# A change to a kernel

A Trainium2 kernel in raw Bass. Each change is traced through the code before it is run; then its result is given, and at the end why.

## The inputs

The reference program's inputs, by name, type and shape:

~~~text
x: float32 [3327, 128]
adj: float32 [3327, 3327]
L0_gnn_W: float32 [128, 128]
L0_gnn_b: float32 [128]
L1_gnn_cmt_weight: float32 [4096, 1]
L1_gnn_W: float32 [128, 128]
L1_gnn_a1: float32 [128, 1]
L1_gnn_a2: float32 [128, 1]
L2_gnn_node_weight: float32 [256, 128]
L2_gnn_node_bias: float32 [128]
L2_gnn_edge_weight: float32 [128, 128]
L2_gnn_edge_bias: float32 [128]
L3_gnn_gat_W: float32 [3, 128, 128]
L3_gnn_gat_a: float32 [3, 256, 1]
L3_gnn_edge_Wih: float32 [384, 128]
L3_gnn_edge_Whh: float32 [384, 128]
L3_gnn_edge_bih: float32 [384]
L3_gnn_edge_bhh: float32 [384]
L3_gnn_node_Wih: float32 [384, 128]
L3_gnn_node_Whh: float32 [384, 128]
L3_gnn_node_bih: float32 [384]
L3_gnn_node_bhh: float32 [384]
~~~

## The kernel

This version passes the check below. Parts that the changes do not touch are left out, as marked.

~~~python
from contextlib import ExitStack
import concourse.bass as bass
from concourse import mybir
from concourse.alu_op_type import AluOpType as ALU
ACT = mybir.ActivationFunctionType
AX = mybir.AxisListType
F32, BF16, F16, F8, I8, I32 = (mybir.dt.float32, mybir.dt.bfloat16, mybir.dt.float16, mybir.dt.float8e4,
                               mybir.dt.int8, mybir.dt.int32)
N, F = 3327, 128
P = 128
TILES = -(-N // P)
NP = TILES * P
GROUPS = TILES // 2
GW = 2 * P
CHUNKS = GROUPS
CW = 2 * GW
TURNED = 6
PLAIN = TILES - TURNED
# ... lines 19 to 25 stand in the diff
FAR = -1e30
MAX_WIDTH = 512
# ... lines 28 to 34 stand in the diff
WINDOWS = 14
HW_ = HEADS * WINDOWS
ROUND64 = 1.5 * 2.0 ** 23
SPAN = 40.0
def program(nc, d, out):
    ctx = ExitStack()
    with ctx:
        def sb(name, shape, dt=F32):
            return ctx.enter_context(nc.sbuf_tensor(name, shape, dt))
        def sem(name):
            return ctx.enter_context(nc.semaphore(name))
        x = sb("x", [P, TILES, F])
        y = sb("y", [P, TILES, F])
        xT = sb("xT", [P, NP])
        es = sb("es", [P, TILES, F])
        es_flat = es[:].rearrange("p t f -> p (t f)")
        shared = sb("shared", [P, NP])
        ring = sb("ring", [P, CHUNKS, CW])
        ring_flat = ring[:].rearrange("p c w -> p (c w)")
        arena = sb("arena", [P, TILES * NP // 4])
        def piece(space, at, width):
            return space[:, at:at + width]
        pos8 = arena[:].bitcast(F8).rearrange("p (t n) -> p t n", t=TILES)
        E = [piece(arena, k * NP, NP) for k in range(3)]
        rows = [piece(arena, 3 * NP, NP), piece(ring_flat, 0, NP), piece(ring_flat, NP, NP)]
        half_ = lambda space, k: space[:, k * NP // 2:(k + 1) * NP // 2].bitcast(BF16)
# ... lines 61 to 67 stand in the diff
        mbc_general = [piece(arena, k * NP, NP) for k in (3, 4)]
        turned_general = piece(arena, 5 * NP, NP)
# ... lines 70 to 72 left out
        WH_END = TILES * P // 2
        oh = piece(shared, WH_END, TILES * HW_ // 2).bitcast(BF16).rearrange("p (q c) -> p q c", c=WINDOWS)
# ... lines 75 to 90 stand in the diff
        gscr, g6 = (piece(bench, k * 6 * TILES, 6 * TILES).rearrange("p (t r) -> p t r", r=6) for k in range(2))
        hb = sb("hb", [P, 2, F])
        ident = sb("ident", [P, P])
        nid = sb("nid", [P, P])
        ones = sb("ones", [P, P])
        selE4 = sb("selE4", [P, 4, 2 * HEADS])
        selE = sb("selE", [P, 2 * HEADS])
        lone = sb("lone", [P, 1])
        others = sb("others", [P, 1])
        W1x = sb("W1x", [P, F + 1])
        W0 = sb("W0", [P, F])
        W1 = sb("W1", [P, F])
        ub_flat = ub[:].rearrange("p a n -> p (a n)")
        W1T = piece(ub_flat, 0, F)
        gWT = piece(ub_flat, F, HEADS * F).rearrange("p (k f) -> p k f", k=HEADS)
# ... lines 106 to 113 stand in the diff
        epsc = sb("epsc", [P, 1])
        padded = hb[:, 1, 0:64]
# ... lines 116 to 118 left out
        gru = sb("gru", [P, 4, G3])
        gb = sb("gb", [P, 2, 4, F])
# ... lines 121 to 125 left out
        rs, sd, D, dg, mn, fin, less_gap, rz = (cols[:, k, :] for k in range(8))
# ... lines 127 to 132 left out
        fm = few[:, 10:12]
        fr = sb("fr", [2, 4])
        row = sb("row", [1, 4])
        flag = sb("flag", [1, 4], I32)
# ... lines 137 to 150 left out
        ps = ctx.enter_context(nc.psum_tensor("ps", [P, 8, MAX_WIDTH], F32))
# ... lines 152 to 156 left out
        def Z0(par):
            return ps[:, (7, 0)[par], 0:GW].rearrange("p (a f) -> p a f", a=2)
        def GT(par):
            return ps[:, 4 + 2 * par:6 + 2 * par, :]
        V_kept = nc.dram_tensor("V_kept", [P, NP], F32, kind="Internal").ap()
# ... lines 162 to 191 stand in the diff
        root = sem("root")
        sd_done = sem("sd_done")
        D_done = sem("D_done")
        xs_done = sem("xs_done")
# ... lines 196 to 207 left out
        scored = sem("scored")
        scores_out = sem("scores_out")
# ... lines 210 to 217 stand in the diff
        exp1_part = sem("exp1_part")
        q1_part = sem("q1_part")
# ... lines 220 to 309 left out
        late_spaces = [one_space, LateCell(shared[:, NP // 2:NP // 2 + 8 * F], one_space),
                       LateCell(es_flat[:, 16 * F:24 * F], one_space)]
# ... lines 312 to 346 stand in the diff
        RP_ACT, FIRST = 5, 4
# ... lines 348 to 370 left out
        def either(eng, section, which, ready=None):
# ... lines 372 to 380 left out
        def ge(eng, s, value):
            if not isinstance(value, int) or value > 0:
                eng.wait_ge(s, value)
# ... lines 384 to 399 left out
        def _(sp):
            early = [(dst, d[name]) for dst, name in ((W0[:], "W0"), (W1[:], "W1"), (W1T, "W1T"), (a1, "a12"))]
# ... lines 402 to 404 left out
            for e in range(2):
                late += [(gb[:, e, 1:4].rearrange("p a f -> p (a f)"), d["gbi"][e:e + 1].to_broadcast([P, G3])),
# ... lines 407 to 445 stand in the diff
                sp.dma_start(dst, src).then_inc(late_in, 16)
            def layer2(general):
                if general:
                    for t in range(TILES):
# ... lines 450 to 454 left out
                        sp.dma_start(EL[0], d["adj"][t // 2, :, t % 2]).then_inc(gl_in, 16)
# ... lines 456 to 528 left out
        def _(pool):
# ... lines 530 to 594 left out
            def heads(general):
                if general:
                    return
                for n in range(HEADS * TILES):
                    t = n % TILES
                    pool.wait_ge(row_in[n % 3], (n // 3 + 1) * 16)
                    cut = row_at(n)[:, t * P:(t + 1) * P]
                    g_.tensor_tensor(cut, cut, nid[:], ALU.mult).then_inc(row_cut, 1)
            either(pool, heads, 2)
            for g in range(GROUPS):
                w = three_spaces[g % 3]
                pool.wait_ge(n_done, GROUPS + g + 1)
                g_.tensor_tensor(w.hm, x[:, 2 * g:2 * g + 2], w.n, ALU.subtract).then_inc(hm_done, 1)
        @block.scalar
        def _(act):
            A_ = nc.scalar.activation
            def copy_u(g):
                act.wait_ge(last_block, g // 2 + 1)
                ge(act, z_done, 2 + g - 1)
                A_(ub[:, g % 2, 0:GW], ps_flat[:, g * GW:(g + 1) * GW], ACT.Copy).then_inc(u_out, 1)
# ... lines 615 to 619 left out
            def roots(n, lo, hi):
                act.wait_ge(mv_done, n + 1)
                A_(std[:, lo:hi], var[:, lo:hi], ACT.Sqrt, bias=epsc[:], scale=1 / F).then_inc(root, 1)
            def turn_copy(n, b, bank, sums=None):
                o_, w = BLOCKS[b]
                act.wait_ge(turned, n + 1)
                if sums is None:
                    A_(xT[:, o_:o_ + w], ps[:, bank, 0:w], ACT.Copy).then_inc(xT_done, 1)
                    return
                real = min(w, N - o_)
                op = A_(xT[:, o_:o_ + real], ps[:, bank, 0:real], ACT.Copy, accum_out=sums[:, b:b + 1])
# ... lines 631 to 658 stand in the diff
                    dot(g - 3)
# ... lines 660 to 663 left out
            def row_scores(b):
                o_, w = BLOCKS[b]
                act.wait_ge(f1_done, b + 1)
                A_(rp[:, o_:o_ + w], ps[:, b, 0:w], ACT.Relu, bias=spans[:, 0:1]).then_inc(rp_done, 1)
            for b in range(NB):
                turn_copy(b, b, TURN1[b], xs7)
                if b == 2:
                    act.wait_ge(small, GAP_READY)
# ... lines 672 to 677 left out
            def layer2(general):
                if general:
                    for b, (o_, w) in enumerate(BLOCKS):
                        act.wait_ge(gl_mm, b + 1)
                        A_(shared[:, o_:o_ + w], ps[:, b, 0:w], ACT.Copy).then_inc(gl_bc, 1)
# ... lines 683 to 844 left out
            def node():
# ... lines 846 to 852 left out
                for g in range(GROUPS):
                    act.wait_ge(u7_done, g + 1)
                    ge(act, g3_done, GROUPS + g - 1)
                    A_(ub[:, g % 2, 0:GW], NU(g % 2), ACT.Copy, scale=1.0 / HEADS).then_inc(u7_out, 1)
# ... lines 857 to 864 left out
                act.wait_ge(small, OUT_READY)
                for t in range(OUT_VE, TILES):
                    A_(x[:, t], y[:, t], ACT.Identity, scale=rstd[:, t:t + 1], bias=diff[:, t:t + 1]).then_inc(x_rest, 1)
# ... lines 868 to 872 left out
        def _(pe):
            mm = nc.tensor.matmul
            pe.sem_inc(z_done, 2)
            pe.wait_ge(consts, CONSTS)
# ... lines 877 to 886 stand in the diff
                for tt in range(2):
                    last = mm(Z(par)[:, tt], lhsT=ub[:, par, tt * P:(tt + 1) * P], rhs=w, start=True, stop=True)
                last.then_inc(z_done, 1)
            def turn(first, before, banks):
                for b, (o_, w) in enumerate(BLOCKS):
                    pe.wait_ge(x_done, first + (o_ + w) // P)
                    if b >= len(banks):
                        pe.wait_ge(xT_done, before + b + 1 - len(banks))
# ... lines 895 to 949 stand in the diff
            keep_busy(3, xT[:, 0:MAX_WIDTH], 5)
            def spread_f1(b):
                o_, w = BLOCKS[b]
                pe.wait_ge(xT_done, b + 1)
                mm(ps[:, b, 0:w], lhsT=w12[:, 0:1].to_broadcast([P, P]), rhs=xT[:, o_:o_ + w], start=True, stop=True).then_inc(f1_done, 1)
            for b, (o_, w) in enumerate(BLOCKS):
# ... lines 956 to 958 left out
                for q in range(w // P):
                    last = nc.tensor.transpose(ps[:, TURN1[b], q * P:(q + 1) * P], x[:, o_ // P + q], ident[:])
# ... lines 961 to 970 stand in the diff
            def layer2(general):
                if general:
                    pe.wait_ge(gl_pre, 1)
                    mm(ps[:, 7, 0:P], lhsT=ones[:], rhs=hb[:, 0], start=True, stop=True).then_inc(gl_row, 1)
# ... lines 975 to 1028 left out
            def heads_vectors():
                pe.wait_ge(late_in, W_LATE)
# ... lines 1031 to 1037 stand in the diff
                        pe.wait_ge(u2_out, b + 1)
                        if negative:
                            pe.wait_ge(un_out, b + 1)
                        if b == 0:
                            pe.wait_ge(z_out, 2 + 2 * GROUPS)
                            pe.wait_ge(small, V6_READY)
                        ge(pe, z2_out, b - 1)
                        parts = [(ub, 0), (upb, 1)] + ([(unb, 2)] if negative else [])
                        for tt, t in enumerate(tiles_of(b)):
                            for k, (u, w) in enumerate(parts):
                                last = mm(ps[:, 6 + b % 2, tt * P:(tt + 1) * P], lhsT=u[:, b % 2, tt * P:(tt + 1) * P],
                                          rhs=W2[:, w], start=(k == 0), stop=(k == len(parts) - 1))
                        last.then_inc(z2_done, 1)
                    for n, b, t, o_, w in chunks():
# ... lines 1052 to 1063 left out
                        first, final = t == 0, t == TILES - 1
# ... lines 1065 to 1255 left out
                def node():
                    def node_gates(g):
# ... lines 1258 to 1264 left out
                        for tt in range(2):
# ... lines 1266 to 1269 left out
                            last = mm(gt[:, F:4 * F], lhsT=ut, rhs=gru[:, 2], start=False, stop=True)
                        last.then_inc(g3_done, 1)
                    for g in range(GROUPS):
# ... lines 1273 to 1275 left out
                        for tt in range(2):
                            last = nc.tensor.transpose(NU(g % 2)[:, tt * P:(tt + 1) * P], es[:, g * 2 + tt], ident[:])
# ... lines 1278 to 1297 left out
        def _(ve):
            v = nc.vector
            steps = [0]
            def step(ins):
                ins.then_inc(small, 1)
                steps[0] += 1
                ve.wait_ge(small, steps[0])
            ve.sem_inc(z_out, 2)
            step(v.memset(epsc[:], EPS))
# ... lines 1307 to 1313 stand in the diff
                step(v.tensor_tensor(W1x[:, 0:F], W1[:], ps[:, 7, P:2 * P], ALU.subtract))
# ... lines 1315 to 1321 stand in the diff
                step(v.tensor_tensor(gru[:, 3], gru[:, 3], ps[:, 6, P:P + G3], ALU.subtract))
                check(steps[0], V6_READY)
# ... lines 1324 to 1328 left out
                step(v.tensor_scalar(state_weights[:, G3:], state_weights[:, G3:], lone[:], None, ALU.mult))
                step(v.tensor_scalar(others[:], lone[:], -1.0, 1.0, ALU.mult, ALU.add))
# ... lines 1331 to 1337 stand in the diff
                step(v.tensor_scalar(w2_sum, w2_sum, -1.0, None, ALU.mult))
            def tile(a, t):
                return a[:, bass.ds(t, 1)].rearrange("p o f -> p (o f)")
            def column(a, t):
# ... lines 1342 to 1412 stand in the diff
                    op = v.bn_stats(stats[:, 2 * g + tt], y[:, 2 * g + tt])
# ... lines 1414 to 1434 left out
            def split_x(c):
                cut = slice(2 * c, 2 * c + 2)
                ve.wait_ge(x_done, TILES + 2 * c + 2)
                v.tensor_copy(x16[:, cut, 0], x[:, cut]).then_inc(x16_done, 1)
                ve.wait_ge(x16_done, 2 * c + 1)
                v.tensor_tensor(x16[:, cut, 1], x[:, cut], x16[:, cut, 0], ALU.subtract).then_inc(x16_done, 1)
            def column_scores(t):
# ... lines 1442 to 1448 left out
                    step(v.tensor_scalar(nf2, f2, -1.0, None, ALU.mult))
                if t == 5:
# ... lines 1451 to 1463 stand in the diff
                    v.tensor_scalar(flag[0:1, 1:2], row[0:1, 2:3], SPAN, None, ALU.is_le)
                    v.scalar_tensor_tensor(flag[0:1, BOTH:BOTH + 1], row[0:1, 2:3], SPAN, flag[0:1, 0:1], ALU.is_le,
                                           ALU.min).then_inc(flag_ready, 1)
# ... lines 1467 to 1955 left out
                node()
            either(ve, heads_and_node, 2)
# ... lines 1958 to 1963 stand in the diff
FR_READY = 21
# ... lines 1965 to 1980 left out
def kernel(**inputs):
# ... lines 1982 to 1987 left out
    adj = np.pad(get("adj"), ((0, pad), (0, pad)))
    adjT = adj.T
# ... lines 1990 to 1992 left out
    arrays = {
# ... lines 1994 to 1999 stand in the diff
        "W1": get("L1_gnn_W"),
# ... lines 2001 to 2019 left out
~~~

## The check

Each version is built for the chip and then run in the instruction-level simulator with its race detector on. The run must end, and the outputs must be finite and agree with the reference within bounds. A version can fail by a data race, a semaphore race, a deadlock, NaN or inf, wrong values, a read of memory that it has not written, or a refusal by the build. The simulator fills memory that was never written with NaN and refuses most reads of bytes that still belong to an earlier tile.

## Change 1, to the kernel above

~~~diff
--- before.py
+++ after.py
@@ -19,7 +19,9 @@
 SC = TURNED * P
 MC = NP - SC
 PITCH = NP // 4
-NAT_STEPS = 24
+STRIP_TILES = TURNED
+TAIL = 3
+LAST_STEPS = TILES - TAIL
 HEADS = 3
 ALPHA = 0.2
 EPS = 1e-5
@@ -28,7 +30,6 @@
 BLOCKS = [(o, min(MAX_WIDTH, NP - o)) for o in range(0, NP, MAX_WIDTH)]
 NB = len(BLOCKS)
 BT = MAX_WIDTH // P
-HALF = 3 * MAX_WIDTH
 G3 = 3 * F
 VR = 6 * HEADS
 WIN = 128.0
@@ -61,7 +62,9 @@
         tops = [half_(shared, 0), half_(arena, 8), half_(arena, 9)]
         below = [half_(arena, 10 + k) for k in range(3)]
         UT = shared
-        nat = [shared[:], es_flat, xT[:], y[:].rearrange("p t f -> p (t f)")]
+        nat = [shared[:], xT[:]]
+        y_flat = y[:].rearrange("p t f -> p (t f)")
+        S = piece(y_flat, 0, MC)
         turned_tile = [piece(ring_flat, 0, NP), piece(ring_flat, NP, NP)]
         EL = [es_flat, turned_tile[1], turned_tile[0], shared[:]]
         rp = xT
@@ -75,16 +78,16 @@
         WS = WH_END + TILES * HW_ // 2
         T3, tw, dl, a0 = (piece(shared, WS + k * BT * HW_, BT * HW_) for k in range(4))
         ub = sb("ub", [P, 2, MAX_WIDTH])
-        thrown = sb("thrown", [P, NP])
+        spare = sb("spare", [P, MC + MC // 2])
+        trash = piece(spare, MC, MC // 2).bitcast(BF16)
         upb = piece(es_flat, 0, 2 * MAX_WIDTH).rearrange("p (a n) -> p a n", a=2)
         unb = piece(es_flat, 16 * F, 2 * MAX_WIDTH).rearrange("p (a n) -> p a n", a=2)
         binned = unb
         bench = sb("bench", [P, 4 * GW])
         stage = piece(bench, 2 * GW, 2 * GW).rearrange("p (a n) -> p a n", a=2)
-        w2_diag = piece(bench, 2 * GW, P)
-        scaled = piece(bench, 0, 4 * P).rearrange("p (a n) -> p a n", a=4)
+        scaled = piece(bench, 0, 8 * P).rearrange("p (a n) -> p a n", a=8)
         hb4 = piece(bench, 0, BT * F).rearrange("p (a f) -> p a f", a=BT)
-        summed0 = piece(bench, 2 * GW, BT * F).rearrange("p (a f) -> p a f", a=BT)
+        summed0 = piece(bench, GW, BT * F).rearrange("p (a f) -> p a f", a=BT)
         nm16 = piece(bench, 2 * GW, 2 * GW).bitcast(F16).rearrange("p (a n) -> p a n", a=2)[:, :, 0:MAX_WIDTH]
         Q78 = TILES * HEADS
         raw, e_, dd, idx, ctr, tt_, r1, r2, v_ = (piece(bench, k * Q78, Q78) for k in range(9))
@@ -106,8 +109,10 @@
         a1 = piece(ub_flat, 4 * F, 2)
         ga = piece(ub_flat, 4 * F + 2, 2 * HEADS).rearrange("p (k a) -> p k a", a=2)
         b2_two = piece(ub_flat, 5 * F, 2 * F).rearrange("p (k f) -> p k f", k=2)
+        quarters = piece(ub_flat, 5 * F, 2 * F).rearrange("p (k f) -> p k f", k=2)
+        w2_diag = piece(ub_flat, 7 * F, F)
         w2_row = hb[:, 1]
-        yw = piece(ring_flat, 0, NP).rearrange("p (t f) -> p t f", t=TILES)
+        yw = shared[:].rearrange("p (t f) -> p t f", t=TILES)
         w12 = sb("w12", [P, 2])
         W2 = sb("W2", [P, 3, F])
         gW = sb("gW", [P, HEADS, F])
@@ -162,30 +167,27 @@
         points_kept = nc.dram_tensor("points_kept", [HEADS, NP], BF16, kind="Internal").ap()
         weights_in = sem("weights_in")
         x_in = sem("x_in")
-        w2_spread = sem("w2_spread")
+        side_product = sem("side_product")
         yw_done = sem("yw_done")
         dot_done = sem("dot_done")
         gl_pre = sem("gl_pre")
         gl_row = sem("gl_row")
         late_in = sem("late_in")
         consts = sem("consts")
-        wprod = sem("wprod")
-        late_prod = sem("late_prod")
-        nat_in = [sem(f"nat_in{k}") for k in range(4)]
-        nat_used = sem("nat_used")
+        strips_in = [sem(f"strips_in{n}") for n in range(STRIP_TILES)]
+        nat_in = [sem("nat_in0"), sem("nat_in1")]
         pos_done = sem("pos_done")
-        tile_in = [sem("tile_in0"), sem("tile_in1")]
+        added = sem("added")
+        tile_in = [sem(f"tile_in{k}") for k in range(4)]
         tile_used = sem("tile_used")
-        rows_turned = sem("rows_turned")
-        last_half = sem("last_half")
-        strip_act = sem("strip_act")
-        strip_ve = sem("strip_ve")
+        kept_used = sem("kept_used")
+        quarter_out = sem("quarter_out")
+        row_total = sem("row_total")
         last_block = sem("last_block")
         summed = sem("summed")
         checked = sem("checked")
         diag_done = sem("diag_done")
         small = sem("small")
-        flag_row = sem("flag_row")
         flag_ready = sem("flag_ready")
         ring_in = [sem(f"ring_in{c}") for c in range(CHUNKS)]
         ring_free = sem("ring_free")
@@ -210,8 +212,6 @@
         picked = sem("picked")
         picked_out = sem("picked_out")
         f1_done = sem("f1_done")
-        span_turned = sem("span_turned")
-        span_spread = sem("span_spread")
         rp_done = sem("rp_done")
         rp_rest = sem("rp_rest")
         low1_part = sem("low1_part")
@@ -312,35 +312,39 @@
         LATE_AT = [3, 9, 15]
         three_spaces = [Cells(ring_flat[:, 16 * F * n:16 * F * (n + 1)]) for n in range(3)]
         state_weights = gb[:, 1].rearrange("p a f -> p (a f)")
-        WEIGHTS_A_TILE, WEIGHTS_PE, WEIGHTS_VE = 4, 8, 9
+        WEIGHTS_A_TILE, WEIGHTS_AT, W2_AT = 4, 8, 12
+        W1_PRODUCTS, W2_SPREAD, FLAG_ROW, SPAN_TURNED, SPAN_SPREAD, LATE_PRODUCTS = range(1, 7)
         OUT_VE, OUT_MID = 14, 20
         CONSTS = 6 + 2 * WINDOWS
         W_EARLY, W_LATE = 16 * 5, 16 * 13
         gru_flat = gru[:].rearrange("p a f -> p (a f)")
         arena_rows = arena[:].rearrange("p (t w) -> p t w", t=TILES)
+        gb_flat = gb[:].rearrange("p e a f -> p (e a f)")
+        aside_strips = {0: piece(gru_flat, 0, SC), 22: piece(gru_flat, SC, SC), 1: piece(gb_flat, 0, SC), 2: piece(y_flat, MC, SC)}
         def strip(t):
-            return piece(gru_flat, 0, SC) if t == 0 else piece(arena, (t - 1) * PITCH, SC)
-        CUTS = [list(range(t, min(t + 4, TILES))) for t in range(1, TILES, 4)]
-        CUTS[-1].append(0)
-        CUT_ACT, CUT_VE = (0,), (1, 2, 3, 4, 5, 6)
+            if t in aside_strips:
+                return aside_strips[t]
+            return piece(spare, (t - 23) * SC, SC) if t > 22 else piece(arena, (t - 1) * PITCH, SC)
         below_zero = less_gap
-        def cut_bank(n, q):
-            return (n * len(CUTS) + q) % 8
-        def cut_copied(eng, c):
-            n, q = divmod(c, len(CUTS))
-            if q in CUT_ACT:
-                eng.wait_ge(strip_act, n * len(CUT_ACT) + CUT_ACT.index(q) + 1)
-            else:
-                eng.wait_ge(strip_ve, n * len(CUT_VE) + CUT_VE.index(q) + 1)
-        def strip_parts(n, q):
-            at = (TURNED - 1 - n) * P
-            full = [t for t in CUTS[q] if t]
-            source = ps[:, cut_bank(n, q), :].rearrange("p (a f) -> p a f", f=P)
-            yield arena_rows[:, full[0] - 1:full[-1], at:at + P], source[:, 0:len(full)]
-            if len(full) < len(CUTS[q]):
-                yield strip(0)[:, at:at + P], source[:, len(full)]
-        def scanned_until(s):
-            return min(TILES, TURNED + max(0, (s + 1) * PLAIN // NAT_STEPS))
+        tile_space = [piece(ring_flat, 0, MC), piece(ring_flat, NP, MC), piece(es_flat, 0, MC), piece(spare, 0, MC)]
+        SLOT = [(0, 1, 2)[s % 3] if s < 8 else (3, 2, 0, 1)[s % 4] for s in range(TILES)]
+        SLOT_BEFORE = [max((j for j in range(s) if SLOT[j] == SLOT[s]), default=None) for s in range(TILES)]
+        def tile_count(s):
+            return 16 * SLOT[:s + 1].count(SLOT[s])
+        def nat_width(t):
+            return min(t + 3, TILES) * P
+        def added_width(t):
+            return min(t - 2, PLAIN) * P
+        def total_count(n):
+            return 2 * n + 2 if n < STRIP_TILES else STRIP_TILES + n + 1
+        def patterned(s):
+            return s + 1 if s < STRIP_TILES - 1 else 2 * s + 2
+        def tile_checked(s):
+            return s + 1 if s < STRIP_TILES else 2 * s + 1
+        def strip_checked(s):
+            return STRIP_TILES + s + 1 if s < STRIP_TILES else 2 * s + 2
+        def columns_added(t):
+            return TILES - (t + 3)
         R2 = 0
         R3 = R2 + NB * TILES
         RELU_TILES = list(range(2, TILES, 3))
@@ -407,39 +411,53 @@
                          (stage[:, e], d["gbh"][e:e + 1, F:].to_broadcast([P, 2 * F])),
                          (gb[:, e, 0], d["gbh"][e:e + 1, 0:F].to_broadcast([P, F]))]
             assert 16 * len(early) == W_EARLY and 16 * len(late) == W_LATE
+            def strip_load(n):
+                at = (TURNED - 1 - n) * P
+                src = d["adjC"][n]
+                ends = gru_flat[:, 0:2 * SC].rearrange("p (a w) -> p a w", a=2)
+                two = src.rearrange("p (a b) f -> p a b f", a=2)
+                for dst, src_ in ((arena_rows[:, 2:21, at:at + P], src[:, 3:22]),
+                                  (spare[:, 0:3 * SC].rearrange("p (a w) -> p a w", a=3)[:, :, at:at + P], src[:, 23:26]),
+                                  (ends[:, 0, at:at + P], src[:, 0]), (ends[:, 1, at:at + P], src[:, 22]),
+                                  (strip(1)[:, at:at + P], src[:, 1]), (strip(2)[:, at:at + P], src[:, 2])):
+                    sp.dma_start(dst, src_).then_inc(strips_in[n], 16)
             def nat_load(n):
-                if n >= 4:
-                    sp.wait_ge(nat_used, n - 3)
-                    sp.wait_ge(rows_turned, min(n - 3, TURNED) * len(CUTS))
-                    if n - 4 >= TURNED:
-                        sp.wait_ge(checked, n - 3 - TURNED)
-                    else:
-                        sp.wait_ge(summed, n - 3)
                 t = TILES - 1 - n
-                sp.dma_start(nat[n % 4], d["adj"][t // 2, :, t % 2]).then_inc(nat_in[n % 4], 16)
+                if n == STRIP_TILES + 1:
+                    sp.wait_ge(x_in, 32)
+                if n >= STRIP_TILES + 2:
+                    sp.wait_ge(diag_done, 2 * (n - 2) + 1)
+                sp.dma_start(nat[n % 2][:, 0:nat_width(t)], d["adj"][t // 2, :, t % 2, 0:nat_width(t)]).then_inc(nat_in[n % 2], 16)
             def tile_load(s):
-                cut = HALF if s == TILES - 1 else MC
-                sp.dma_start(turned_tile[s % 2][:, 0:cut], d["adjR"][TILES - 1 - s, :, 0:cut]).then_inc(tile_in[s % 2], 16)
-                if cut < MC:
-                    sp.dma_start(turned_tile[s % 2][:, cut:MC], d["adjR"][TILES - 1 - s, :, cut:MC]).then_inc(last_half, 16)
+                before = SLOT_BEFORE[s]
+                if s == 8:
+                    sp.wait_ge(kept_used, STRIP_TILES - 1)
+                    sp.wait_ge(checked, strip_checked(STRIP_TILES - 1))
+                    sp.wait_ge(pos_done, patterned(STRIP_TILES))
+                if before is not None:
+                    sp.wait_ge(tile_used, before + 1)
+                    sp.wait_ge(checked, tile_checked(before))
+                    sp.wait_ge(pos_done, patterned(before))
+                    sp.wait_ge(added, before + 1)
+                sp.dma_start(tile_space[SLOT[s]], d["adjR"][TILES - 1 - s, :, 0:MC]).then_inc(tile_in[SLOT[s]], 16)
             sp.sem_inc(ring_free, CHUNKS)
-            for n in range(4):
-                nat_load(n)
-            nat_load(4)
-            nat_load(5)
-            sp.dma_start(x[:], d["x"]).then_inc(x_in, 16)
+            strip_load(0)
+            sp.dma_start(x[:, PLAIN:], d["x"][:, PLAIN:]).then_inc(x_in, 16)
+            strip_load(1)
             tile_load(0)
+            strip_load(2)
             tile_load(1)
-            loaded = TURNED
-            for s in range(TILES):
-                if s >= 2:
-                    sp.wait_ge(tile_used, s - 1)
-                    sp.wait_ge(pos_done, s - 1)
-                    tile_load(s)
-                while loaded < min(TILES, scanned_until(s - 2) + (2, 2, 3)[s] if s < 3 else scanned_until(s - 2) + 4):
-                    nat_load(loaded)
-                    loaded += 1
-                for dst, src in early[WEIGHTS_A_TILE * (s - 2):WEIGHTS_A_TILE * (s - 1)] if s >= 2 else []:
+            strip_load(3)
+            tile_load(2)
+            strip_load(4)
+            strip_load(5)
+            tile_load(3)
+            sp.dma_start(x[:, 0:PLAIN], d["x"][:, 0:PLAIN]).then_inc(x_in, 16)
+            for s in range(4, TILES):
+                if s + 2 < TILES:
+                    nat_load(s + 2)
+                tile_load(s)
+                for dst, src in early[WEIGHTS_A_TILE * (s - 5):WEIGHTS_A_TILE * (s - 4)] if s >= 5 else []:
                     sp.dma_start(dst, src).then_inc(weights_in, 16)
             sp.wait_ge(y_done, GROUPS)
             for dst, src in late:
@@ -631,28 +649,56 @@
                 if real < w:
                     op = A_(xT[:, o_ + real:o_ + w], ps[:, bank, real:w], ACT.Copy)
                 op.then_inc(xT_done, 1)
+            def quarter_copy(n):
+                act.wait_ge(row_total, 2 * n + 1)
+                A_(quarters[:, n % 2], ps[:, 7, n % 2 * P:(n % 2 + 1) * P], ACT.Copy).then_inc(quarter_out, 1)
+            def row_root(n):
+                t = TILES - 1 - n
+                act.wait_ge(row_total, total_count(n))
+                total = ps[:, 7, 2 * P + 2 * t:2 * P + 2 * t + 1]
+                if n < STRIP_TILES:
+                    A_(sd[:, t:t + 1], total, ACT.Sqrt, bias=ones[:, 0:1], scale=1 / 32).then_inc(sd_done, 1)
+                else:
+                    act.wait_ge(summed, n - STRIP_TILES + 1)
+                    A_(sd[:, t:t + 1], total, ACT.Sqrt, bias=rs[:, t:t + 1]).then_inc(sd_done, 1)
             def row_sums(n):
                 t = TILES - 1 - n
-                act.wait_ge(nat_in[n % 4], (n // 4 + 1) * 16)
-                if n == 0:
-                    act.wait_ge(consts, 1)
-                if n > TURNED:
-                    act.wait_ge(checked, n - TURNED)
-                A_(thrown[:], nat[n % 4], ACT.Copy, accum_out=rs[:, t:t + 1]).then_inc(summed, 1)
-                act.wait_ge(summed, n + 1)
-                A_(sd[:, t:t + 1], rs[:, t:t + 1], ACT.Sqrt, bias=ones[:, 0:1]).then_inc(sd_done, 1)
-                if n >= TURNED:
-                    A_(thrown[:], nat[n % 4], ACT.Relu, scale=-1.0, accum_out=below_zero[:, t:t + 1]).then_inc(checked, 1)
-            def strip_copies(n):
-                for q in CUT_ACT:
-                    act.wait_ge(rows_turned, n * len(CUTS) + q + 1)
-                    for dst, src in strip_parts(n, q):
-                        op = A_(dst, src, ACT.Copy)
-                    op.then_inc(strip_act, 1)
-            for n in range(TILES):
-                row_sums(n)
-                if n < TURNED:
-                    strip_copies(n)
+                act.wait_ge(nat_in[n % 2], (n - STRIP_TILES) // 2 * 16 + 16)
+                part = nat[n % 2][:, 0:nat_width(t)]
+                A_(part, part, ACT.Copy, accum_out=rs[:, t:t + 1]).then_inc(summed, 1)
+            def tile_check(s):
+                t = TILES - 1 - s
+                act.wait_ge(tile_in[SLOT[s]], tile_count(s))
+                ge(act, checked, tile_checked(s) - 1)
+                A_(trash, tile_space[SLOT[s]], ACT.Relu, scale=-1.0, accum_out=below_zero[:, t:t + 1]).then_inc(checked, 1)
+            def strip_check(s):
+                t = TILES - 1 - s
+                act.wait_ge(checked, strip_checked(s) - 1)
+                A_(trash[:, 0:SC], strip(t), ACT.Relu, scale=-1.0, accum_out=mn[:, t:t + 1]).then_inc(checked, 1)
+            act.wait_ge(consts, 1)
+            quarter_copy(0)
+            row_root(0)
+            quarter_copy(1)
+            row_root(1)
+            tile_check(0)
+            for s in range(1, STRIP_TILES - 1):
+                quarter_copy(s + 1)
+                row_root(s + 1)
+                if s == STRIP_TILES - 2:
+                    row_sums(s + 2)
+                    row_root(s + 2)
+                tile_check(s)
+            for s in range(STRIP_TILES - 1, TILES):
+                if s + 2 < TILES:
+                    row_sums(s + 2)
+                    row_root(s + 2)
+                tile_check(s)
+                if s == STRIP_TILES - 1:
+                    for n in range(STRIP_TILES):
+                        act.wait_ge(strips_in[n], 96)
+                        strip_check(n)
+                else:
+                    strip_check(s)
             for g in range(GROUPS):
                 copy_u(g)
                 if g >= 3:
@@ -877,10 +923,10 @@
             def weight_products():
                 pe.wait_ge(weights_in, W_EARLY)
                 mm(ps[:, 7, 0:2], lhsT=W1T, rhs=a1, start=True, stop=True)
-                mm(ps[:, 7, P:2 * P], lhsT=lone[:].to_broadcast([P, P]), rhs=W1[:], start=True, stop=True).then_inc(wprod, 1)
+                mm(ps[:, 7, P:2 * P], lhsT=lone[:].to_broadcast([P, P]), rhs=W1[:], start=True, stop=True).then_inc(side_product, 1)
             def spread_w2():
                 pe.wait_ge(small, DIAG_READY)
-                mm(ps[:, 7, 3 * P:4 * P], lhsT=ones[:], rhs=w2_diag, start=True, stop=True).then_inc(w2_spread, 1)
+                mm(ps[:, 7, 3 * P:4 * P], lhsT=ones[:], rhs=w2_diag, start=True, stop=True).then_inc(side_product, 1)
             def product(seq, g, par, w, Z):
                 pe.wait_ge(u_out, seq * GROUPS + g + 1)
                 pe.wait_ge(z_out, seq * GROUPS + g + (2 if is_(g, 0) else 1))
@@ -895,55 +941,88 @@
                     for q in range(w // P):
                         last = nc.tensor.transpose(ps[:, banks[b % len(banks)], q * P:(q + 1) * P], x[:, o_ // P + q], ident[:])
                     last.then_inc(turned, 1)
-            def turn_rows(n):
-                pe.wait_ge(nat_in[n % 4], (n // 4 + 1) * 16)
-                for q, tiles in enumerate(CUTS):
-                    c = n * len(CUTS) + q
-                    if c >= 8:
-                        cut_copied(pe, c - 8)
-                    for k, t in enumerate(tiles):
-                        last = nc.tensor.transpose(ps[:, cut_bank(n, q), k * P:(k + 1) * P], nat[n % 4][:, t * P:(t + 1) * P], ident[:])
-                    last.then_inc(rows_turned, 1)
-            for n in range(TURNED):
-                turn_rows(n)
-            pe.wait_ge(strip_act, TURNED * len(CUT_ACT))
-            pe.wait_ge(strip_ve, TURNED * len(CUT_VE))
-            for s in range(TILES):
+            def quarter_sums(n):
+                at = (TURNED - 1 - n) * P
+                pe.wait_ge(strips_in[n], 96)
+                ge(pe, sd_done, n)
+                for q in range(TILES):
+                    part = 32 * (q % 4)
+                    last = mm(ps[part:part + 32, 7, n % 2 * P:(n % 2 + 1) * P], lhsT=ones[:, 0:32], rhs=strip(q)[:, at:at + P],
+                              start=(q < 4), stop=(q >= TILES - 4))
+                last.then_inc(row_total, 1)
+            def total(n):
+                t = TILES - 1 - n
+                ge(pe, sd_done, n)
+                if n == WEIGHTS_AT + 2:
+                    pe.wait_ge(small, W1_READY)
+                if n == W2_AT + 2:
+                    pe.wait_ge(small, W2_READY)
+                if n < STRIP_TILES:
+                    pe.wait_ge(quarter_out, n + 1)
+                    rows_ = quarters[:, n % 2]
+                else:
+                    pe.wait_ge(added, columns_added(t))
+                    rows_ = S[:, t * P:(t + 1) * P]
+                mm(ps[:, 7, 2 * P + 2 * t:2 * P + 2 * t + 2], lhsT=rows_, rhs=ones[:, 0:2], start=True, stop=True).then_inc(row_total, 1)
+            def column(s, b, start=False, stop=False):
                 t = TILES - 1 - s
-                first, final = s == 0, s == TILES - 1
-                if s == WEIGHTS_PE:
+                o_, w = BLOCKS[b]
+                at = t % BT * P
+                def itself():
+                    mm(ps[:, b, at:at + P], lhsT=scaled[:, s % 8], rhs=ident[:], start=False, stop=False)
+                if not start and t // BT == b:
+                    itself()
+                moving = strip(t)[:, o_ - MC:o_ - MC + w] if o_ >= MC else tile_space[SLOT[s]][:, o_:o_ + w]
+                op = mm(ps[:, b, 0:w], lhsT=scaled[:, s % 8], rhs=moving, start=start, stop=stop)
+                if start and t // BT == b:
+                    itself()
+                return op
+            quarter_sums(0)
+            total(0)
+            quarter_sums(1)
+            for s in range(LAST_STEPS):
+                if s < STRIP_TILES - 1 and s:
+                    quarter_sums(s + 1)
+                if s == WEIGHTS_AT:
+                    pe.wait_ge(sd_done, s + 2)
                     weight_products()
-                if s == WEIGHTS_VE + 3:
+                if s == W2_AT:
+                    pe.wait_ge(sd_done, s + 2)
                     spread_w2()
+                if s == STRIP_TILES - 1:
+                    for k in range(STRIP_TILES - 1):
+                        column(k, 5, start=(k == 0)).then_inc(kept_used, 1)
                 pe.wait_ge(xs_done, s + 1)
-                if final:
+                for k, b in enumerate((6, 0, 1, 2, 3, 4) if s < STRIP_TILES - 1 else (5, 6, 0, 1, 2, 3, 4)):
+                    if b == 0:
+                        pe.wait_ge(tile_in[SLOT[s]], tile_count(s))
+                    op = column(s, b, start=(s == 0))
+                    if b == 4:
+                        op.then_inc(tile_used, 1)
+                    if k == 2:
+                        if s < STRIP_TILES - 1:
+                            total(s + 1)
+                        if s >= STRIP_TILES - 2:
+                            total(s + 2)
+                    if k == 5 and s == LAST_STEPS - 1:
+                        total(s + 3)
+            for b in range(NB):
+                for s in range(LAST_STEPS, TILES):
+                    if b == 0:
+                        pe.wait_ge(xs_done, s + 1)
+                        pe.wait_ge(tile_in[SLOT[s]], tile_count(s))
+                    op = column(s, b, stop=(s == TILES - 1))
+                op.then_inc(last_block, 1)
+                if b == 0:
                     pe.wait_ge(small, MIN_READY)
-                    mm(ps[0:1, 7, 2 * P:3 * P], lhsT=fin[:, 0:1], rhs=ident[:], start=True, stop=True).then_inc(flag_row, 1)
-                for b in (0, 1, 2, 3, 4, 5, 6) if final else (5, 6, 0, 1, 2, 3, 4):
-                    o_, w = BLOCKS[b]
-                    at = t % BT * P
-                    def itself():
-                        mm(ps[:, b, at:at + P], lhsT=scaled[:, s % 4], rhs=ident[:], start=False, stop=False)
-                    if b == 0:
-                        pe.wait_ge(tile_in[s % 2], (s // 2 + 1) * 16)
-                    if final and o_ == HALF:
-                        pe.wait_ge(last_half, 16)
-                    if not first and t // BT == b:
-                        itself()
-                    moving = strip(t)[:, o_ - MC:o_ - MC + w] if o_ >= MC else turned_tile[s % 2][:, o_:o_ + w]
-                    op = mm(ps[:, b, 0:w], lhsT=scaled[:, s % 4], rhs=moving, start=first, stop=final)
-                    if final:
-                        op.then_inc(last_block, 1)
-                    elif b == 4:
-                        op.then_inc(tile_used, 1)
-                    if first and t // BT == b:
-                        itself()
-                    if final and b:
-                        if b == 1:
-                            pe.wait_ge(flag_ready, 1)
-                        product(0, b - 1, (b - 1) % 2, W0[:], Z0)
-            for g in range(NB - 1, GROUPS):
-                product(0, g, g % 2, W0[:], Z0)
+                    pe.wait_ge(sd_done, TILES)
+                    mm(ps[0:1, 7, 2 * P:3 * P], lhsT=fin[:, 0:1], rhs=ident[:], start=True, stop=True).then_inc(side_product, 1)
+                if b == 1:
+                    pe.wait_ge(flag_ready, 1)
+                if b:
+                    for g in (2 * b - 2, 2 * b - 1):
+                        product(0, g, g % 2, W0[:], Z0)
+            product(0, GROUPS - 1, (GROUPS - 1) % 2, W0[:], Z0)
             def keep_busy(bank, rhs, times):
                 for _ in range(times):
                     mm(ps[:, bank, :], lhsT=ident[:], rhs=rhs, start=True, stop=True)
@@ -961,10 +1040,10 @@
                 last.then_inc(turned, 1)
                 if b == 1:
                     pe.wait_ge(small, FM_READY)
-                    nc.tensor.transpose(ps[0:2, 7, P:2 * P], fm, ident[:]).then_inc(span_turned, 1)
+                    nc.tensor.transpose(ps[0:2, 7, P:2 * P], fm, ident[:]).then_inc(side_product, 1)
                 if b == 2:
                     pe.wait_ge(small, FR_READY)
-                    mm(ps[:, 7, 2 * P:2 * P + 2], lhsT=ones[0:2, :], rhs=fr[:, 2:4], start=True, stop=True).then_inc(span_spread, 1)
+                    mm(ps[:, 7, 2 * P:2 * P + 2], lhsT=ones[0:2, :], rhs=fr[:, 2:4], start=True, stop=True).then_inc(side_product, 1)
                 if b:
                     spread_f1(b - 1)
             spread_f1(NB - 1)
@@ -1031,7 +1110,7 @@
                 pe.wait_ge(z_out, 2 + 2 * GROUPS)
                 for k in range(HEADS):
                     mm(ps[:, 6, 2 * k:2 * k + 2], lhsT=gWT[:, k], rhs=ga[:, k], start=True, stop=True)
-                mm(ps[:, 6, P:P + G3], lhsT=lone[:].to_broadcast([P, P]), rhs=gru[:, 3], start=True, stop=True).then_inc(late_prod, 1)
+                mm(ps[:, 6, P:P + G3], lhsT=lone[:].to_broadcast([P, P]), rhs=gru[:, 3], start=True, stop=True).then_inc(side_product, 1)
             def after_layer2(negative):
                 def layer3(negative):
                     def product3(b):
@@ -1307,7 +1386,7 @@
             ve.wait_ge(consts, CONSTS)
             def weight_steps():
                 ve.wait_ge(weights_in, W_EARLY)
-                ve.wait_ge(wprod, 1)
+                ve.wait_ge(side_product, W1_PRODUCTS)
                 step(v.tensor_copy(w12[:], ps[:, 7, 0:2]))
                 step(v.tensor_scalar(w2_diag, ident[:], w12[:, 1:2], None, ALU.mult))
                 check(steps[0], DIAG_READY)
@@ -1315,7 +1394,7 @@
                 step(v.tensor_copy(W1x[:, F:F + 1], lone[:]))
                 step(v.tensor_reduce(selE[:], selE4[:].rearrange("p a q -> p q a"), AX.X, ALU.add))
             def late_steps():
-                ve.wait_ge(late_prod, 1)
+                ve.wait_ge(side_product, LATE_PRODUCTS)
                 step(v.memset(padded, 0.0))
                 v.tensor_copy(some[:, 0:HEADS], selE[:, 0:HEADS])
                 step(v.tensor_copy(v6[:, 0:2 * HEADS].rearrange("p (a k) -> p a k", a=2), ps[:, 6, 0:2 * HEADS].rearrange("p (k a) -> p a k", a=2)))
@@ -1331,7 +1410,7 @@
                 step(v.tensor_copy(ident16, ident[:]))
                 check(steps[0], LATE_READY)
             def w2_steps():
-                ve.wait_ge(w2_spread, 1)
+                ve.wait_ge(side_product, W2_SPREAD)
                 step(v.tensor_copy(w2_row, ps[:, 7, 3 * P:4 * P]))
                 check(steps[0], W2_READY)
                 step(v.tensor_reduce(w2_sum, w2_row, AX.X, ALU.add))
@@ -1342,71 +1421,89 @@
                 return a[:, bass.ds(t, 1)]
             def column2(a, g):
                 return a[:, bass.ds(g * 2, 2)]
-            def scale(s):
-                t = TILES - 1 - s
-                ve.wait_ge(sd_done, s + 1)
+            def scale(n):
+                t = TILES - 1 - n
+                if n == 0:
+                    ve.wait_ge(x_in, 16)
+                if n == STRIP_TILES:
+                    ve.wait_ge(x_in, 32)
+                if n == 8:
+                    ve.wait_ge(kept_used, STRIP_TILES - 1)
+                ge(ve, tile_used, n - 7)
+                ve.wait_ge(sd_done, n + 1)
                 v.reciprocal(D[:, t:t + 1], sd[:, t:t + 1]).then_inc(D_done, 1)
-                ve.wait_ge(D_done, s + 1)
-                if s >= 4:
-                    ve.wait_ge(tile_used, s - 3)
-                v.tensor_scalar(scaled[:, s % 4], x[:, t], D[:, t:t + 1], None, ALU.mult).then_inc(xs_done, 1)
+                ve.wait_ge(D_done, n + 1)
+                v.tensor_scalar(scaled[:, n % 8], x[:, t], D[:, t:t + 1], None, ALU.mult).then_inc(xs_done, 1)
             def scan(n):
                 t = TILES - 1 - n
-                ve.wait_ge(nat_in[n % 4], (n // 4 + 1) * 16)
-                ge(ve, diag_done, n)
-                v.tensor_tensor(hb[:, 0], nat[n % 4][:, t * P:(t + 1) * P], ident[:], ALU.mult).then_inc(nat_used, 1)
-                ve.wait_ge(nat_used, n + 1)
+                if n < STRIP_TILES:
+                    ve.wait_ge(strips_in[n], 96)
+                    own = strip(t)[:, t * P - MC:(t + 1) * P - MC]
+                else:
+                    ve.wait_ge(summed, n - STRIP_TILES + 1)
+                    own = nat[n % 2][:, t * P:(t + 1) * P]
+                ge(ve, diag_done, 2 * n)
+                v.tensor_tensor(hb[:, 0], own, ident[:], ALU.mult).then_inc(diag_done, 1)
+                ve.wait_ge(diag_done, 2 * n + 1)
                 v.tensor_reduce(dg[:, t:t + 1], hb[:, 0], AX.X, ALU.add).then_inc(diag_done, 1)
-            def strip_copies(n):
-                for q in CUT_VE:
-                    ve.wait_ge(rows_turned, n * len(CUTS) + q + 1)
-                    for dst, src in strip_parts(n, q):
-                        op = v.tensor_copy(dst, src)
-                    op.then_inc(strip_ve, 1)
-            def pattern(s):
+            def tile_pattern(s):
                 t = TILES - 1 - s
-                ge(ve, tile_used, s)
-                if s == TILES - 1:
-                    ve.wait_ge(flag_row, 1)
-                    step(v.tensor_reduce(row[0:1, 0:1], ps[0:1, 7, 2 * P:3 * P], AX.X, ALU.min))
-                    v.tensor_scalar(flag[0:1, 0:1], row[0:1, 0:1], 0.0, None, ALU.is_ge).then_inc(flag_ready, 1)
+                ve.wait_ge(tile_in[SLOT[s]], tile_count(s))
+                v.tensor_scalar(pos8[:, t, 0:MC], tile_space[SLOT[s]], 0.0, None, ALU.is_gt, saturate=False).then_inc(pos_done, 1)
+            def row_clear(s):
+                ve.wait_ge(tile_used, min(s, LAST_STEPS))
+                ve.wait_ge(kept_used, STRIP_TILES - 1)
+                ve.wait_ge(checked, strip_checked(s - 1))
+                ve.wait_ge(pos_done, 2 * s)
+            def strip_pattern(s):
+                t = TILES - 1 - s
+                v.tensor_scalar(pos8[:, t, MC:], strip(t), 0.0, None, ALU.is_gt, saturate=False).then_inc(pos_done, 1)
+            def add_column(s):
+                t = TILES - 1 - s
+                if t < 3:
+                    ve.sem_inc(added, 1)
+                    return
+                w = added_width(t)
+                ge(ve, added, s)
                 if s == 0:
-                    ve.wait_ge(strip_act, TURNED * len(CUT_ACT))
-                    ve.wait_ge(strip_ve, TURNED * len(CUT_VE))
-                for q in ([t] if s == 0 else []) + ([t - 1] if t else []):
-                    v.tensor_reduce(mn[:, q:q + 1], strip(q), AX.X, ALU.min)
-                v.tensor_scalar(pos8[:, t, MC:], strip(t), 0.0, None, ALU.is_gt, saturate=False)
-                ve.wait_ge(tile_in[s % 2], (s // 2 + 1) * 16)
-                cut = HALF if s == TILES - 1 else MC
-                op = v.tensor_scalar(pos8[:, t, 0:cut], turned_tile[s % 2][:, 0:cut], 0.0, None, ALU.is_gt, saturate=False)
-                if cut < MC:
-                    ve.wait_ge(last_half, 16)
-                    op = v.tensor_scalar(pos8[:, t, cut:MC], turned_tile[s % 2][:, cut:MC], 0.0, None, ALU.is_gt, saturate=False)
-                op.then_inc(pos_done, 1)
-            for n in range(TURNED):
-                scan(n)
-                strip_copies(n)
-            ve.wait_ge(x_in, 16)
-            for s in range(4):
-                scale(s)
+                    v.tensor_scalar(S, tile_space[SLOT[s]], lone[:], None, ALU.add).then_inc(added, 1)
+                else:
+                    v.tensor_tensor(S[:, 0:w], S[:, 0:w], tile_space[SLOT[s]][:, 0:w], ALU.add).then_inc(added, 1)
+            scale(0)
             for s in range(TILES):
-                if 4 <= s + 1 < TILES:
+                if s == STRIP_TILES - 1:
+                    for n in range(STRIP_TILES - 1):
+                        strip_pattern(n)
+                if s >= STRIP_TILES - 1:
+                    row_clear(s)
+                    strip_pattern(s)
+                tile_pattern(s)
+                if s < STRIP_TILES - 1:
                     scale(s + 1)
-                for n in range(scanned_until(s - 1), scanned_until(s)):
-                    scan(n)
-                pattern(s)
-                if s == WEIGHTS_VE:
+                add_column(s)
+                if s < STRIP_TILES - 1:
+                    scan(s)
+                if s == STRIP_TILES - 2:
+                    scan(s + 1)
+                if s == WEIGHTS_AT:
                     weight_steps()
-                if s == WEIGHTS_VE + 4:
+                if s == W2_AT:
                     w2_steps()
-                if s == TILES - 2:
-                    ve.wait_ge(diag_done, TILES)
-                    ve.wait_ge(checked, PLAIN)
-                    ve.wait_ge(pos_done, TILES - 1)
-                    v.tensor_reduce(fin[:, 0:1], mn[:, :], AX.X, ALU.min)
-                    step(v.tensor_reduce(fin[:, 1:2], below_zero[:, 0:PLAIN], AX.X, ALU.max))
-                    step(v.scalar_tensor_tensor(fin[:, 0:1], fin[:, 1:2], -1.0, fin[:, 0:1], ALU.mult, ALU.min))
-                    check(steps[0], MIN_READY)
+                if STRIP_TILES - 2 <= s < TILES - 2:
+                    scan(s + 2)
+                    if s < LAST_STEPS:
+                        scale(s + 2)
+                    if s == LAST_STEPS - 1:
+                        scale(s + 3)
+            ve.wait_ge(diag_done, 2 * TILES)
+            ve.wait_ge(checked, strip_checked(TILES - 1))
+            v.tensor_reduce(fin[:, 0:1], mn[:, :], AX.X, ALU.max)
+            step(v.tensor_reduce(fin[:, 1:2], below_zero[:, :], AX.X, ALU.max))
+            step(v.scalar_tensor_tensor(fin[:, 0:1], fin[:, 1:2], -1.0, fin[:, 0:1], ALU.mult, ALU.subtract))
+            check(steps[0], MIN_READY)
+            ve.wait_ge(side_product, FLAG_ROW)
+            step(v.tensor_reduce(row[0:1, 0:1], ps[0:1, 7, 2 * P:3 * P], AX.X, ALU.min))
+            v.tensor_scalar(flag[0:1, 0:1], row[0:1, 0:1], 0.0, None, ALU.is_ge).then_inc(flag_ready, 1)
             def statistics0(g):
                 ve.wait_ge(y_done, g + 1)
                 for tt in range(2):
@@ -1451,13 +1548,13 @@
                     step(v.tensor_reduce(fm[:, 1:2], nf2, AX.X, ALU.max))
                     check(steps[0], FM_READY)
                 if t == 9:
-                    ve.wait_ge(span_turned, 1)
+                    ve.wait_ge(side_product, SPAN_TURNED)
                     step(v.tensor_reduce(fr[:, 0:1], ps[0:2, 7, P:2 * P], AX.X, ALU.max))
                 if t == 10:
                     step(v.tensor_scalar(fr[:, 2:4], ident[0:2, 0:2], fr[:, 0:1], None, ALU.mult))
                     check(steps[0], FR_READY)
                 if t == 15:
-                    ve.wait_ge(span_spread, 1)
+                    ve.wait_ge(side_product, SPAN_SPREAD)
                     step(v.tensor_copy(spans, ps[:, 7, 2 * P:2 * P + 2]))
                 if t == 16:
                     step(v.tensor_tensor(row[0:1, 2:3], spans[0:1, 0:1], spans[0:1, 1:2], ALU.add))
@@ -1958,6 +2055,7 @@
 def check(got, want):
     assert got == want, (got, want)
 DIAG_READY = 3
+W1_READY = 4
 W2_READY = 7
 MIN_READY = 11
 FM_READY = 19
@@ -1994,6 +2092,7 @@
         "adj": adj.reshape(GROUPS, 2, P, NP).transpose(0, 2, 1, 3),
         "adjB": wide.reshape(TILES, P, NB, MAX_WIDTH).transpose(2, 0, 1, 3),
         "adjR": adjT.reshape(TILES, P, NP),
+        "adjC": adjT.reshape(TILES, P, TILES, P)[:, :, :PLAIN - 1:-1].transpose(2, 1, 0, 3),
         "x": xin.reshape(TILES, P, F).transpose(1, 0, 2),
         "W0": get("L0_gnn_W"),
         "b0": get("L0_gnn_b")[None],
~~~

### Trace

1. Hunks, in order.
   - Constants: LAST_STEPS=23; HALF is dropped. With TILES=26: NP=3328, SC=768, MC=2560, PITCH=832.
   - Memory: `nat` is now shared and xT. S is y[0:2560]. `thrown` becomes `spare` (3840 words, its upper part `trash`). `scaled` has 8 slots. `summed0`, `w2_diag` and `yw` move; `quarters` is new.
   - Semaphores: `strips_in`, `added`, four `tile_in`, `kept_used`, `quarter_out`, `row_total`; `side_product` merges six.
   - Helpers: strips aside, SLOT, counts. SP: strip, tile, nat and x loads.
   - ACT: quarter copies, roots, checks. PE: sums, `column`, tail of three steps. VE: scale, scan, patterns, `add_column`, `fin`. Host: `adjC`.

2. Host layout. `adjC[n,p,q,f]` is adjT[q*128+p, (25-n)*128+f]. `strip_load` puts it at `at=(5-n)*128`, so strip(q) is adjT row tile q, columns 2560 on. The six DMAs cover q=3..21, 23..25, 0, 22, 1 and 2, which is all 26, and 6*16=96 matches the waits.

3. Degrees, n<6. Each `quarter_sums` matmul gives 32 equal rows in one quadrant. Four quadrants are summed by `total`, so 32 times the row sum results; `scale=1 / 32` undoes this, and bias 1 adds the self loop's 1. `start=(q < 4)` opens one group per quadrant and q=22..25 close them. The Trainium skill's PSUM page says the bits are cleared per bank and written quadrant, so the four open groups do not disturb each other.

4. Degrees, n>=6. nat covers column tiles below t+3; S holds tiles t'>=t+3, since `added_width(t')` is (t'-2)*128. For t=19 that is tiles 22..25, `columns_added`=4. Where is the self loop's 1? S is seeded with `lone[:]` added; its name and its use as a selector suggest one partition holding 1, so each column gains 1. Its definition is left out.

5. Bank 7. `row_total` after n=0..5 is 12, and total(6) makes 13 = 6+6+1. Each PE write there waits `sd_done` n, so the previous root has read; total(n) waits `quarter_out`. At s=8 the weight products wait sd_done 10 and total(10) waits W1_READY=4; steps are epsc 1, w12 2, w2_diag 3, W1x 4. At s=12 sd_done 14 and W2_READY=7 do the same. `fin` brings 11 = MIN_READY. The flag row waits sd_done 26, and product 0 waits `flag_ready`. No two engines meet there.

6. Do patterns overwrite strips still needed? pos8 row t covers strip(t+1) in arena row t. Rows 25..21, 1 and 0 hold no strip. At s=5 row 20 holds strip 21: `row_clear(5)` needs tile_used 5, kept_used 5, checked 11 and pos_done 10. ACT gives tile checks 1..6 and strip checks 7..12, so 11 is strip_check(4); VE has 5 tile plus 5 strip patterns. At s=23 row 2 holds strip 3, last used in step 22; tile_used 23 includes blocks 5 and 6, issued before block 4. All readers are covered.

7. Is a strip column read before it lands? Block 6 is tiles 24 and 25, loads n=1,0; `quarter_sums(1)` waits for those before step 0. Block 5 (n=2..5) is held until s=5, after quarter_sums(5).

8. Scaled slots: scale(8) rewrites slot 0 after kept_used 5 and tile_used 1. scale(25) needs tile_used 18, i.e. step 17. The tail uses slots 7, 0 and 1, bench words 896..1023 and 0..255; `summed0` at 256..767 avoids them. It overlaps `hb4` (0..511), whose uses are left out.

9. Tile spaces. SLOT begins 0,1,2,0,1,2,0,1, then 3,2,0,1. tile_load(3) needs tile_used, checked, pos_done and added at 1. tile_load(8) into spare over strips 23..25 needs kept_used 5, checked 12, pos_done 14; their last readers lie within that. Each slot's semaphore has one DMA at a time, because the reload waits every reader.

10. Can `x_in`=16 be met by the second x DMA? That DMA is issued after tile_load(3), whose tile_used 1 requires scale(0) to have passed its wait. Not a race. weights_in is waited only at the full 80.

11. Could the fifth early DMA (its target is left out) hit `quarters`? It follows nat_load(8), which waits diag_done 13; scan(6) waits summed 1, and ACT issues that after row_root(5), hence after total(5).

12. Deadlock, start: strips 0 and 1, x's tail and tile 0 are issued unwaited. PE runs step 0; row_root(1) and tile_check(0) follow, releasing tile_load(3). At s=4 ACT does quarter_copy(5), row_root(5), row_sums(6), row_root(6); total(6) needs added 4, already made by add_column(3).

13. Middle, s=8: VE's row_clear needs ACT's iteration 7, whose row_root(9) needs PE step 7 and added 7. nat_load(10) needs scan(8), from VE step 6. Every dependence points backwards.

14. Last: at VE s=22, scale(25) needs row_root(25), total(25) (PE step 22, k==5) and added 23, which add_column(22) already gave. nat_load(25) needs diag_done 47, from VE s=21. VE's later `sem_inc(added)` cannot fire before add_column(22) ends, as scan(24) waits on a later VE completion. No cycle.

15. Layer 0: for products 2b-2 and 2b-1, `copy_u` reads bank b-1, already counted in `last_block`. Product 1 overwrites bank 0 after u_out 2. y tiles 20 on (strip 2) come from product 10, after block 6. S is last read by total(25). gru and gb loads wait y_done. `yw` in shared follows the last scan through flag_ready.

16. `side_product` is raised by PE alone in order 1..6. The `fin` sign: minus both negative-part sums, `is_ge` 0 as before. SBUF grows by 512 words, 2 KiB; the total cannot be formed from printed lines.

17. Remaining risk: left-out readers of `thrown`, of rs[:,20:26], or of `hb4` beside `summed0`. The riskiest printed access is pattern row t over strip(t+1), closed by `row_clear`. No printed line gives a fault, so a pass is forecast.

Verdict before the run: it passes the check (chance of passing: 77 in 100).

### Result

The version passed the check.

## Why change 1 passed

A near version failed with a data race:

~~~text
PsumBankConflict: PSUM bank conflict (core 0): PE WRITE(ps) and the earlier Activation READ(ps) both use PSUM bank 7, partitions 0-31, and nothing orders them: the earlier instruction is Activation instruction #2 and engine PE is only synchronized with Activation instructions through #1.
Prior Instruction I-2242 : ACT Activation wait:S[row_total]>=2 out=[dt.float32@cols_set+51:[[416, 128], [1, 1]]] in=[dt.float32@ps_set+3890:[[4096, 128], [1, 1]], dt.float32@ones_set:[[128, 128], [1, 1]], 0.03125, 0] func=ActivationFunctionType.Sqrt  update:S[sd_done]++1
[cut]
~~~

From that version to this one (the hunks that bear on the fault; 8 others are left out):

~~~diff
--- before.py
+++ after.py
@@ -943,5 +945,5 @@
                 at = (TURNED - 1 - n) * P
                 pe.wait_ge(strips_in[n], 96)
-                ge(pe, quarter_out, n - 1)
+                ge(pe, sd_done, n)
                 for q in range(TILES):
                     part = 32 * (q % 4)
@@ -951,4 +953,9 @@
             def total(n):
                 t = TILES - 1 - n
+                ge(pe, sd_done, n)
+                if n == WEIGHTS_AT + 2:
+                    pe.wait_ge(small, W1_READY)
+                if n == W2_AT + 2:
+                    pe.wait_ge(small, W2_READY)
                 if n < STRIP_TILES:
                     pe.wait_ge(quarter_out, n + 1)
@@ -977,7 +984,9 @@
                 if s < STRIP_TILES - 1 and s:
                     quarter_sums(s + 1)
-                if s == WEIGHTS_PE:
+                if s == WEIGHTS_AT:
+                    pe.wait_ge(sd_done, s + 2)
                     weight_products()
-                if s == WEIGHTS_VE + 3:
+                if s == W2_AT:
+                    pe.wait_ge(sd_done, s + 2)
                     spread_w2()
                 if s == STRIP_TILES - 1:
@@ -1007,5 +1016,8 @@
                 if b == 0:
                     pe.wait_ge(small, MIN_READY)
+                    pe.wait_ge(sd_done, TILES)
                     mm(ps[0:1, 7, 2 * P:3 * P], lhsT=fin[:, 0:1], rhs=ident[:], start=True, stop=True).then_inc(side_product, 1)
+                if b == 1:
+                    pe.wait_ge(flag_ready, 1)
                 if b:
                     for g in (2 * b - 2, 2 * b - 1):
~~~

The easiest place to break was PSUM bank 7 in the degree phase. PE writes quarter sums, totals and side products there while ACT reads the totals for each square root.

The near version shows it. Its blamed ACT instruction waits `S[row_total]>=2`, scales by 0.03125 and reads offset 3890, which is 7*512 + 306. 306 is 2*128 + 2*25, so it is `row_root(0)`. The PE write on partitions 0-31 is not named. It is likely `quarter_sums(1)`, issued right after `total(0)`. There `ge(pe, quarter_out, n - 1)` asks for 0 and waits for nothing, and `total(0)` had waited only for `quarter_copy(0)`, ACT instruction #1.

In this version `quarter_sums(1)` has `ge(pe, sd_done, n)` with n = 1, so the root has finished reading. `total` carries the same wait. The products wait `sd_done` at `s + 2`, the flag row waits `sd_done` at `TILES`, and `W1_READY`, `W2_READY` and `flag_ready` hold PE back until VE has read.

The rule comes from the message and from the Trainium skill's PSUM page: two engines must not touch one bank and quadrant unordered, even at different columns. By that page a TensorE write meeting a ScalarE read raises a collision error on trn2; not run here.

The trace in hindsight. The forecast was right. Step 5 decided it: "Each PE write there waits `sd_done` n, so the previous root has read" is the very order the near version lacked, and its counts (12 and 13 for `row_total`, 10 and 14 for `sd_done`, 4, 7 and 11 for `small`) recount.

Step 4 rested on a guess that `lone` holds a single 1, since its definition is left out; the pass supports it as far as the value check reaches. Steps 8 and 17 left open unseen uses of `hb4`, of `thrown` and of rs[:,20:26]; the run showed no failure from them. Step 16's SBUF total could not be formed, but the build accepted it.

To carry over. When a change makes PE write a PSUM bank from which ACT reads small results, check that each PE write waits for the last ACT read of that bank and quadrant, not just for an earlier copy out of it.
